# A change to a kernel

A Trainium2 kernel in raw Bass. Each change is traced through the code before it is run; then its result is given, and at the end why.

## The inputs

The reference program's inputs, by name, type and shape:

~~~text
x: float32 [8, 512, 256]
ctx_1024: float32 [8, 512, 256]
L0_attn_Wk: float32 [128, 256]
L0_attn_bk: float32 [128]
L0_attn_Wv: float32 [128, 256]
L0_attn_bv: float32 [128]
L0_attn_Wq: float32 [128, 256]
L0_attn_bq: float32 [128]
L0_attn_Wo: float32 [256, 128]
L0_attn_bo: float32 [256]
L0_xattn_w_q: float32 [256, 256]
L0_xattn_b_q: float32 [256]
L0_xattn_w_k: float32 [256, 256]
L0_xattn_b_k: float32 [256]
L0_xattn_w_v: float32 [256, 256]
L0_xattn_b_v: float32 [256]
L0_xattn_w_o: float32 [256, 256]
L0_xattn_b_o: float32 [256]
L0_ffn_W_qkv: float32 [256, 768]
L0_ffn_b_qkv: float32 [768]
L0_ffn_W_gate: float32 [256, 8]
L0_ffn_b_gate: float32 [8]
L0_ffn_W_experts: float32 [8, 256, 256]
L0_ffn_b_experts: float32 [8, 256]
~~~

## The kernel

This version passes the check below. Parts that the changes do not touch are left out, as marked.

~~~python
from contextlib import ExitStack
import concourse.bass as bass
from concourse import mybir
F32 = mybir.dt.float32
I32 = mybir.dt.int32
F32R = mybir.dt.float32r
ALU = mybir.AluOpType
ACT = mybir.ActivationFunctionType
AX_X = mybir.AxisListType.X
P = 128
B, T, D = 8, 512, 256
DC = D // P
TB = T // P
MEM = 128
H, HD = 16, 16
G, HG = 4, 4
E = 8
TERMS = 3
ROWS = TERMS * HD
VW = HD + 4
SHIFT = 2
SIDES = 2
PAIRS = H // SIDES
HALF = PAIRS // DC
RING = 3
Q_PART = (0, 0, 1)
K_PART = (0, 1, 0)
GATE_W = P // TB
LATE_COLS = D - HG * HD
EPS = 1e-5
DECAY, RATE = 0.99, 0.01
A_AT = [0, 512, 896, 1152]
PHASES = [("C", 0)] + [ph for n in range(B - 1) for ph in (("C", n + 1), ("S", n))] + [("S", B - 1)]
PHASE = {ph: p for p, ph in enumerate(PHASES)}
SLOTS = G * TB
MAX_LEAD = 6
GROUPS = G * len(PHASES)
LIN_FIRST = {"q1": (-23, 0), "k1": (-23, 1), "v1": (-22, 0), "s0": (-22, 1), "s1": (-21, 0), "s23": (-21, 1),
             "o1": (-20, 0), "y01": (-19, 0), "y23": (-19, 1), "kc0": (-18, 0), "cv0": (-18, 0), "x0": (-17, 1),
             "x1": (-16, 0), "qc0": (-15, 0), "cv1": (-15, 1), "kc1": (-14, 1), "qc1": (-7, 1),
             "stats01": (-19, 1), "stats23": (-18, 0), "aggr": (-18, 0), "root": (-18, 0), "apply01": (-18, 1),
             "apply23": (-18, 1),
             "x_bias": (-21, 0), "x1_bias": (-17, 0), "load_xT": (-21, 1), "load_x": (-12, 0), "load_ctx": (-12, 0)}
LIN_SECOND = {"q1": (-13, 1), "k1": (-6, 1), "v1": (-14, 0), "s0": (-5, 1), "s1": (-4, 1), "s23": (-3, 1),
              "o1": (-2, 1), "y01": (-1, 1), "y23": (0, 1), "kc0": (2, 1), "x0": (4, 0), "x1": (5, 0), "qc0": (6, 1),
              "cv0": (3, 1), "cv1": (4, 1), "kc1": (8, 1), "qc1": (10, 1),
              "stats01": (0, 0), "stats23": (1, 0), "aggr": (1, 0), "root": (1, 1), "apply01": (2, 0), "apply23": (2, 1),
              "x_bias": (-4, 0), "x1_bias": (20, 1), "load_xT": (-4, 0), "load_x": (3, 0), "load_ctx": (12, 0)}
LIN_THIRD = {"q1": (-37, 1), "k1": (-36, 1), "v1": (-41, 1), "s0": (-35, 1), "s1": (-34, 1), "s23": (-33, 1),
# ... lines 50 to 52 left out
LIN = {"q1": (-36, 1), "k1": (-33, 1), "v1": (-32, 1), "s0": (-27, 0), "s1": (-25, 0), "s23": (-24, 0),
# ... lines 54 to 56 left out
       "apply23": (-17, 0),
       "x_bias": (-27, 0), "x1_bias": (7, 0), "load_xT": (-31, 0), "load_x": (-17, 1), "load_ctx": (-1, 0)}
MID_LONG = {"hT0": (20, 0), "hT1": (20, 1), "cy0": (21, 1), "cy1": (22, 1), "x2T0": (27, 0), "x2T1": (28, 0),
            "gate": (29, 0), "gateT": (31, 0), "combT": (33, 1), "be0": (36, 0), "be1": (37, 0), "k3c0": (34, 0), "q3c0": (35, 1),
            "v3a": (38, 0), "v3b": (39, 1), "k3c1": (42, 0), "q3c1": (43, 1),
            "stats01": (22, 1), "stats23": (23, 1), "aggr": (24, 0), "root": (24, 1), "apply01": (25, 1),
            "apply23": (26, 0), "g_exp": (32, 0), "choose": (32, 1), "choose_end": (33, 0)}
MID_SHORT = {"hT0": (17, 0), "hT1": (17, 0), "cy0": (17, 0), "cy1": (17, 1), "x2T0": (19, 0), "x2T1": (19, 0),
# ... lines 65 to 68 left out
LAST = {"sum": (3, 0), "stats01": (4, 0), "stats23": (4, 1), "aggr": (5, 0), "root": (5, 1), "apply01": (7, 0),
        "apply23": (8, 0), "out": (9, 0)}
END = {**LAST, "sum": (-1, 0), "stats01": (-1, 1), "stats23": (1, 0), "aggr": (1, 1)}
MOE_LONG = [(33, 1), (35, 0)] + [(s, 1) for s in (36, 37, 40, 44, 45, 46, 47, 48, 49, 52)] + \
           [(53, 0), (55, 0), (56, 0), (57, 1)]
MOE_FIRST = [(24, 1), (25, 1), (28, 0), (29, 1), (30, 1), (31, 0), (31, 1), (32, 1), (33, 0), (33, 1), (35, 1), (36, 1), (37, 0),
             (39, 0), (40, 0), (41, 0)]
MOE_LAST_BUT_ONE = [(33, 1), (35, 0)] + [(s, 1) for s in (36, 37, 39, 40, 41)] + [(43, 0), (44, 0)] + \
                   [(s, 1) for s in (44, 45, 46, 47, 48)] + [(50, 0), (50, 1)]
MOE_LAST = [(24, 1), (25, 1), (28, 1)] + [(s, 1) for s in range(31, 44)]
MOE_ENTRIES = TB * E // 2 + 2
UNITS_LIN = ("q1", "k1", "v1", "s0", "s1", "s23", "o1", "y01", "y23", "x0", "x1", "kc0", "qc0", "cv0", "cv1", "kc1", "qc1")
UNITS_MID = ("hT0", "hT1", "cy0", "cy1", "x2T0", "x2T1", "k3c0", "q3c0", "gate", "gateT", "k3c1", "q3c1", "v3a", "v3b",
             "combT", "be0", "be1")
FIRST_HALF, LAST_HALF = 2 * -23, 2 * (SLOTS * len(PHASES) + 10)
def start_of(kind, n):
    return SLOTS * PHASE[kind, n]
def lin_table(n):
    return LIN_FIRST if n == 0 else LIN_SECOND if n == 1 else {**LIN, **LIN_THIRD} if n == 2 else LIN
def lin_at(task, n):
    slot, half = lin_table(n)[task]
    return 2 * (slot + (start_of("C", n) if n >= 2 else 0)) + half
def mid_at(task, n):
    slot, half = (MID_SHORT if n in (0, B - 1) else MID_LONG)[task]
    return 2 * (slot + start_of("C", n)) + half
def last_at(task, n):
    slot, half = (END if n == B - 1 else LAST)[task]
    return 2 * (slot + start_of("S", n) + SLOTS) + half
def moe_at(n, k):
    table = MOE_FIRST if n == 0 else MOE_LAST if n == B - 1 else MOE_LAST_BUT_ONE if n == B - 2 else MOE_LONG
    slot, half = table[k]
    return 2 * (slot + start_of("C", n)) + half
def wanted(g):
    return g in (G * PHASE["C", 0] + G - 1, G * PHASE["C", B - 1] + G - 1, GROUPS - 1)
def soon(task, n):
    return task in ("hT0", "hT1", "x2T0", "x2T1") and n in (0, B - 1)
def first_out(task, n):
    return soon(task, n) or task in ("k3c0", "q3c0") and n in (0, B - 1)
def quick(k, n):
    return k == 0 and n == 0 or k == 1 and n in (0, B - 1)
def heads_slot(g):
    return 4 * g + (4 if wanted(g) else 6)
def plan_units():
    halves = {t: [] for t in range(FIRST_HALF, LAST_HALF + 1)}
# ... lines 113 to 129 left out
UNITS = plan_units()
ORDER = [unit for t in sorted(UNITS) for unit in UNITS[t]]
PLACE = {unit: u for u, unit in enumerate(ORDER)}
NORM = ("stats01", "stats23", "aggr", "apply23")
EARLY_OUT = ("s0", "s1", "s23", "v1", "y01", "y23", "cv0", "cv1", "cy0", "cy1", "v3a", "v3b", "shift", "gateT")
SPLITS = ("kc0", "kc1", "qc0", "qc1", "k3c0", "k3c1", "q3c0", "q3c1")
def own_signal(task):
    return task in SPLITS or task in ("be0", "be1", "shift", "heads", "gateT", "x2T0", "x2T1") or task.startswith("moe")
TAKEN = {unit: sum(not own_signal(ORDER[v][0]) for v in range(u % 2, u + 1, 2)) for u, unit in enumerate(ORDER)}
ENTRY = {}
# ... lines 140 to 142 left out
def plan_others():
    halves = {e: {t: [] for t in range(FIRST_HALF, LAST_HALF + 1)} for e in ("dve", "pool", "act", "sp")}
    for n in range(B):
        halves["pool"][lin_at("root", n)].append(("root", 0, n))
        halves["pool"][mid_at("root", n)].append(("root", 1, n))
        halves["pool"][last_at("root", n)].append(("root", 2, n))
        for task in ("sum", "apply01", "apply23"):
            halves["pool" if n + 1 < B else "dve"][last_at(task, n)].append((task, 2, n))
        for task in ("apply01", "apply23"):
            halves["dve" if task == "apply23" and quick(0, n) else "act"][lin_at(task, n)].append((task, 0, n))
            halves["dve" if task == "apply23" and quick(1, n) else "act"][mid_at(task, n)].append((task, 1, n))
        for task in ("stats01", "stats23", "aggr"):
            halves["dve"][lin_at(task, n)].append((task, 0, n))
            halves["dve"][mid_at(task, n)].append((task, 1, n))
            halves["dve"][last_at(task, n)].append((task, 2, n))
        for task in ("choose", "choose_end"):
            halves["dve"][mid_at(task, n)].append((task, 1, n))
        halves["act"][mid_at("g_exp", n)].append(("g_exp", 1, n))
        halves["pool"][lin_at("x_bias", n)].append(("x_bias", 0, n))
        halves["pool"][lin_at("x1_bias", n)].append(("x1_bias", 1, n))
        if n + 1 < B:
            for task in ("load_xT", "load_x", "load_ctx"):
                halves["sp"][lin_at(task, n)].append((task, n + 1))
        halves["sp"][last_at("out", n)].append(("out", n))
        for c in range(DC):
            for layer, at, names in (("C", lin_at, ("kc", "qc")), ("S", mid_at, ("k3c", "q3c"))):
                for kind, name in zip("kq", names):
                    halves["sp"][at(f"{name}{c}", n) + 1].append(("stack_" + kind, 2 * PHASE[layer, n] + c))
    for (task, n), k in ENTRY.items():
        t = mid_at(task, n) if task in ("be0", "be1") else moe_at(n, int(task[3:]))
        halves["pool"][t + 1].append((task, 1, n))
    for g in range(GROUPS):
        halves["act"][2 * (4 * g + 4) + 1].append(("oT", g, None))
        halves["sp"][2 * (4 * g - 2) + 1].insert(0, ("shift", g))
    return halves
OTHERS = plan_others()
FIRST = ("wq1", "wk1", "bq1", "bk1")
EARLY = ("wv1", "bv1", "decay", "wo1", "bo1", "ident")
STAGED = ("we", "wqkv3")
def head_tile(i):
    g, n = i // (HG * TB), i % (HG * TB)
    return g, n // (TB * SIDES), n // SIDES % TB, n % SIDES
def decoder(nc, x, xT, ctxT, w, out):
    with ExitStack() as ctx:
        def sb(name, shape, dt=F32):
            return ctx.enter_context(nc.sbuf_tensor(name, shape, dt))
        def sem(name):
            return ctx.enter_context(nc.semaphore(name))
        W = {name: sb("w_" + name, list(ap.shape)) for name, ap in w.items() if name not in STAGED}
        ident = W["ident"]
# ... lines 193 to 201 left out
        v1 = lin[:, 1280:1280 + TB * MEM].rearrange("p (n m) -> p n m", n=TB)
        headsT = lin[:, 0:DC * T].rearrange("p (c t) -> p c t", c=DC)
        o1T = sb("o1T", [P, T])
        combT = o1T[0:E, :]
        gateT = sb("gateT", [P, P])[:]
        x1 = sb("x1", [P, TB, D])
        x1b = sb("x1b", [P, TB, D])
        x2 = sb("x2", [P, 2, TB, D])
        x2T_part = (sb("x2T_hi", [P, DC, T]), sb("x2T_lo", [P, DC, T]))
        part = {n: sb(n + "_parts", [P, 2, T]) for n in "qk"}
        qs = sb("qs", [P, RING, HALF, T])
        ks = sb("ks", [P, RING, HALF, T])
        v2 = [sb(f"v2_{n}", [P, TB, H * VW + 32 - VW]) for n in range(2)]
        probs = sb("probs", [P, 3, SIDES, T])
        oT = sb("oT", [P, T])
# ... lines 217 to 231 left out
        g_e = sb("g_e", [P, TB, E])
        g_s = sb("g_s", [P, 2, TB])
        g_p = sb("g_p", [P, TB, E])
        above = sb("above", [P, TB, E, E])
        tied = sb("tied", [P, TB, E, E])
        rank = sb("rank", [P, TB, E])
        comb = sb("comb", [P, TB, E])
        moe = sb("moe", [P, 2, 512])
        we_part = (sb("we_hi", [P, DC, E * D]), sb("we_lo", [P, DC, E * D]))
        w3_part = (sb("w3_hi", [P, DC, 3 * D]), sb("w3_lo", [P, DC, 3 * D]))
        w3_stage = (heads[:].rearrange("p n d -> p (n d)").rearrange("p (c d) -> p c d", c=DC),
                    moe[:, 0, :].rearrange("p (c d) -> p c d", c=DC))
# ... lines 244 to 246 left out
        sc = ctx.enter_context(nc.psum_tensor("sc", [P, SIDES, 512], F32))
        mx = ctx.enter_context(nc.psum_tensor("mx", [P, 3, 512], F32))
        ms = ctx.enter_context(nc.psum_tensor("ms", [P, 2, 512], F32))
        op = ctx.enter_context(nc.psum_tensor("op", [P, 512], F32))
        w_first, w_in, w_late, we_in = sem("w_first"), sem("w_in"), sem("w_late"), sem("we_in")
        scaled, we_cut, w3_in, w3_cut, fills = sem("scaled"), sem("we_cut"), sem("w3_in"), sem("w3_cut"), sem("fills")
        x_in, xT_in, ctx_in, y_out = sem("x_in"), sem("xT_in"), sem("ctx_in"), sem("y_out")
        stack_in = {"k": sem("stack_k_in"), "q": sem("stack_q_in")}
        shift_in = [sem(f"shift_in{n}") for n in range(2)]
        ms_t = [sem(f"ms_t{n}") for n in range(2)]
        ms_out = [sem(f"ms_out{n}") for n in range(2)]
        max_t, max_out = sem("max_t"), sem("max_out")
        score, exp_out, pv, oT_out = sem("score"), sem("exp_out"), sem("pv"), sem("oT_out")
        part_high = {"k": sem("k_high"), "q": sem("q_high")}
        part_low = {"k": sem("k_low"), "q": sem("q_low")}
# ... lines 262 to 267 left out
        g_step, g_exp = sem("g_step"), sem("g_exp")
        moe_out, acc = sem("moe_out"), sem("acc")
        LN_STEPS = (12, 12, 10)
        G_STEPS = 12
        LATE = tuple(n for n in w if n not in FIRST + EARLY + STAGED)
        block = ctx.enter_context(nc.Block())
        def unit_bank(unit):
            return ms[:, PLACE[unit] % 2, :]
        def wait_unit(eng, *unit):
            eng.wait_ge(ms_t[PLACE[unit] % 2], PLACE[unit] // 2 + 1)
        def wait_unit_out(eng, task, n):
            if task in SPLITS:
                eng.wait_ge(part_low[task[0]], half_stack(task, n) + 1)
            elif task in ("be0", "be1") or task.startswith("moe"):
                eng.wait_ge(moe_out, 2 * ENTRY[task, n] + 2)
            elif task == "shift":
                eng.wait_ge(shift_out, n + 1)
            elif task == "heads":
                eng.wait_ge(heads_out, n + 1)
            elif task == "gateT":
                eng.wait_ge(g_step, G_STEPS * n + 1)
            elif task in ("x2T0", "x2T1"):
                eng.wait_ge(x2_low, DC * n + int(task[3]) + 1)
            else:
                eng.wait_ge(ms_out[PLACE[task, n] % 2], TAKEN[task, n])
        def half_stack(task, n):
            return 2 * PHASE["S" if "3" in task else "C", n] + int(task[-1])
        def stack_of(g):
            return 2 * (g // G) + g % G // 2
        @block.sync
        def _(sp):
            def load(name, n):
                if name == "load_xT":
                    if n >= 1:
                        wait_unit(sp, "k1", n - 1)
                        wait_unit(sp, "v1", n - 1)
                    sp.dma_start(xT_s[:], xT[n:n + 1].rearrange("o (c p) t -> p (o c) t", p=P)).then_inc(xT_in, 16)
                elif name == "load_x":
                    if n >= 1:
                        sp.wait_ge(ln_out[0], TB * n)
                    sp.dma_start(x_s[:], x[n:n + 1].rearrange("o (n p) d -> p (o n) d", p=P)).then_inc(x_in, 16)
                else:
                    if n >= 1:
                        wait_unit(sp, "kc1", n - 1)
                        wait_unit(sp, "cv1", n - 1)
                    sp.dma_start(ctxT_s[:], ctxT[n:n + 1].rearrange("o (c p) t -> p (o c) t", p=P)).then_inc(ctx_in, 16)
            def stack(name, e):
                dst, which = (ks, K_PART) if name == "k" else (qs, Q_PART)
                sp.wait_ge(part_low[name], e + 1)
                if e == 0:
                    sp.wait_ge(fills, 5)
                if e >= RING:
                    sp.wait_ge(score, 2 * 8 * (e - RING + 1))
                    sp.wait_ge(max_t, 32 * (e - RING + 1))
                for side in range(SIDES if (name, e) != ("q", 0) else 1):
                    for r in range(TERMS):
                        at = 64 * side + HD * r
                        sp.dma_start(dst[at:at + HD, e % RING, :, :],
                                     part[name][64 * side:64 * side + 64, which[r], :]).then_inc(stack_in[name], 16)
            def shift(g):
                sp.wait_ge(shift_out, g + 1)
                wide = HG // SIDES
                first = wide * (g % 2)
                for side in range(SIDES):
                    at = 64 * side + ROWS
                    rows = SHIFT * wide * TB
                    sp.dma_start(qs[at:at + SHIFT, stack_of(g) % RING, first:first + wide, :]
                                 .rearrange("a h (n t) -> a (h n) t", n=TB),
                                 shift_r[rows * side:rows * side + rows, g % 2, :]).then_inc(shift_in[g % 2], 16)
            def output(n):
                if n + 1 < B:
                    sp.wait_ge(ln_out[2], TB * (n + 1))
                    sp.dma_start(out[n:n + 1].rearrange("o (n p) d -> p (o n) d", p=P), x2[:, n % 2, :, :]).then_inc(y_out, 16)
                else:
                    for h in range(2):
                        sp.wait_ge(ln_out[2], TB * n + 2 * h + 2)
                        sp.dma_start(out[n:n + 1, 2 * h * P:2 * h * P + 2 * P].rearrange("o (n p) d -> p (o n) d", p=P),
                                     x2[:, n % 2, 2 * h:2 * h + 2, :]).then_inc(y_out, 16)
# ... lines 346 to 353 left out
            for k in range(2):
                sp.dma_start(w3_stage[k], w["wqkv3"][:, :, W3_COLS[k]]).then_inc(w3_in, 16)
            for c in range(DC):
                sp.dma_start(we_stage[c], w["we"][:, c, :]).then_inc(we_in, 16)
            for t in range(FIRST_HALF, LAST_HALF + 1):
                for task, n in OTHERS["sp"][t]:
                    if task == "shift":
                        shift(n)
# ... lines 362 to 369 left out
        def _(pe):
            def mm(dst, lhsT, rhs, first, last):
                return nc.tensor.matmul(dst, lhsT, rhs, start=first, stop=last, skip_group_check=True)
            def busy(times, wide, bank=op):
                a, b = (oT[:, 0:P], oT[:, 0:wide]) if bank is op else (ident[:], W["decay"][:, 0:wide])
                for _ in range(times):
                    mm(bank[:, 0:wide], a, b, True, True)
            def project(dst, wt, src, cols):
                for c in range(DC):
                    last = mm(dst, wt[:, c, cols], src[:, c, :], c == 0, c == DC - 1)
                return last
# ... lines 381 to 410 left out
            def unit(task, n):
# ... lines 412 to 481 left out
                elif task in ("v3a", "v3b"):
# ... lines 483 to 485 left out
                    if n == 0:
                        pe.wait_ge(w3_cut, 4)
                    last = project_part_rows(bank, D, x2T_part, w3_part, slice(2 * D, 3 * D), (2 * h, 2 * h + 1))
                elif task == "gate":
# ... lines 490 to 492 left out
                elif task == "gateT":
                    wait_unit_out(pe, "gate", n)
                    last = nc.tensor.transpose(bank[:, 0:P], gateT, ident[:])
                elif task == "combT":
                    pe.wait_ge(g_step, G_STEPS * (n + 1))
                    for t in range(TB):
                        last = nc.tensor.transpose(bank[0:E, t * P:t * P + P], comb[:, t, :], ident[:])
                elif task in ("be0", "be1"):
                    wait_unit_out(pe, "combT", n)
                    for j in range(2):
                        t = 2 * int(task[2]) + j
                        last = mm(bank[:, j * D:j * D + D], combT[:, t * P:t * P + P], W["be"][:], True, True)
                else:
                    k = int(task[3:])
                    t, pair = k // (E // 2), k % (E // 2)
# ... lines 508 to 515 left out
                last.then_inc(ms_t[u % 2], 1)
            def max_tiles(i):
                g, pair, t, _ = head_tile(i)
                e = stack_of(g)
                if i % 32 == 0:
                    for name in "kq":
                        pe.wait_ge(stack_in[name], 16 * TERMS * SIDES * (e + 1))
                if i >= 2:
                    pe.wait_ge(max_out, i - 1)
                for side in range(SIDES):
                    at = 64 * side
                    mm(mx[:, (i + side) % 3, :], qs[at:at + ROWS, e % RING, 2 * (g % 2) + pair, t * P:t * P + P].bitcast(F32R),
                       ks[at:at + ROWS, e % RING, 2 * (g % 2) + pair, :].bitcast(F32R), True, True).then_inc(max_t, 1)
            def scores(s, h):
                g, kb = s // TB, s % TB
                e = stack_of(g)
                if 2 * s + h >= 1:
                    pe.wait_ge(exp_out, 2 * s + h)
                if kb == 0 and h == 0:
                    pe.wait_ge(shift_in[g % 2], 16 * SIDES * (g // 2 + 1))
                for side in range(SIDES):
                    at = 64 * side
                    last = mm(sc[:, side, :],
                              ks[at:at + ROWS + SHIFT, e % RING, 2 * (g % 2) + h, kb * P:kb * P + P].bitcast(F32R),
                              qs[at:at + ROWS + SHIFT, e % RING, 2 * (g % 2) + h, :].bitcast(F32R), True, True)
                last.then_inc(score, 1)
            def values(s):
                g, kb = s // TB, s % TB
                p = g // G
                pe.wait_ge(exp_out, 2 * s + 2)
                if s % SLOTS == 0:
                    layer, n = PHASES[p]
                    for name in ("cv0", "cv1") if layer == "C" else ("v3a", "v3b"):
                        wait_unit_out(pe, name, n)
                if kb == 0 and g >= 1:
                    pe.wait_ge(oT_out, g)
                for j in range(HG):
                    at = (HG * (g % G) + j) * VW
                    last = mm(op[32 * j:32 * j + 32, :], v2[p % 2][:, kb, at:at + 32],
                              probs[:, (2 * s + j // 2) % 3, j % 2, :], kb == 0, kb == TB - 1)
                last.then_inc(pv, 1)
# ... lines 557 to 590 left out
        def _(act):
            def copy(dst, src, bias=None):
                if bias is None:
                    return nc.scalar.activation(dst, src, ACT.Copy)
                return nc.scalar.activation(dst, src, ACT.Identity, bias=bias, scale=1.0)
            def high(task, n):
                name, c = task[0], int(task[-1])
                e = half_stack(task, n)
                bias = {"kc": W["bk2"], "qc": bq2, "k3": W["bk3"], "q3": bq3}[task[0:2]]
                if e >= 1:
                    act.wait_ge(stack_in[name], 16 * TERMS * SIDES * e)
                wait_unit(act, task, n)
                copy(part[name][:, 0, :].bitcast(F32R), unit_bank((task, n)), bias[:, c:c + 1]).then_inc(part_high[name], 1)
            def take_out(task, n):
                bank = unit_bank((task, n))
                done = ms_out[PLACE[task, n] % 2]
                if task in ("q1", "k1"):
                    if n >= 1:
                        wait_unit(act, "qc1", n - 1)
                    wait_unit(act, task, n)
                    copy(q1T if task == "q1" else k1T, bank, W["b" + task][:, 0:1]).then_inc(done, 1)
                elif task == "o1":
                    wait_unit(act, task, n)
                    copy(o1T[:], bank).then_inc(done, 1)
                elif task in ("x0", "x1"):
                    wait_unit(act, task, n)
                    copy(x1T[:, int(task[1]), :], bank).then_inc(done, 1)
                elif task in ("hT0", "hT1"):
                    wait_unit(act, task, n)
                    copy(headsT[:, int(task[2]), :], bank).then_inc(done, 1)
                elif task in ("x2T0", "x2T1"):
                    wait_unit(act, task, n)
                    copy(x2T_part[0][:, int(task[3]), :].bitcast(F32R), bank).then_inc(x2_high, 1)
                elif task == "gate":
                    wait_unit(act, task, n)
                    copy(gateT, bank[:, 0:P]).then_inc(done, 1)
                elif task == "combT":
                    wait_unit(act, task, n)
                    copy(combT, bank[0:E, :]).then_inc(done, 1)
                elif task in ("be0", "be1"):
                    k = ENTRY[task, n]
                    wait_unit(act, task, n)
                    if k >= 2:
                        act.wait_ge(acc, 2 * (k - 1))
                    copy(moe[:, k % 2, :], bank).then_inc(moe_out, 2)
                elif task.startswith("moe"):
                    k = ENTRY[task, n]
                    t, pair = int(task[3:]) // (E // 2), int(task[3:]) % (E // 2)
                    wait_unit(act, task, n)
                    act.wait_ge(g_step, G_STEPS * (n + 1))
                    if k >= 2:
                        act.wait_ge(acc, 2 * (k - 1))
                    for j in range(2):
                        e = 2 * pair + j
                        nc.scalar.activation(moe[:, k % 2, j * D:j * D + D], bank[:, j * D:j * D + D], ACT.Copy,
                                             scale=comb[:, t, e:e + 1]).then_inc(moe_out, 1)
            def exps(s, h):
                act.wait_ge(score, 2 * s + h + 1)
                if s - 1 + h >= 1:
                    act.wait_ge(pv, s - 1 + h)
                nc.scalar.activation(probs[:, (2 * s + h) % 3, :, :], sc[:], ACT.Exp).then_inc(exp_out, 1)
# ... lines 652 to 678 left out
            for t in range(FIRST_HALF, LAST_HALF + 1):
# ... lines 680 to 707 left out
                if t == lin_at("qc0", 0) + 1:
                    act.wait_ge(part_low["q"], 1)
                    for i in range(TERMS):
                        act.dma_start(qs[64 + HD * i:64 + HD * i + HD, 0, :, :],
                                      part["q"][64:128, Q_PART[i], :]).then_inc(stack_in["q"], 16)
                if t == lin_at("kc1", 0) + 1:
                    act.wait_ge(we_in, 16 * DC)
                    for c in range(DC):
                        copy(we_part[0][:, c, :].bitcast(F32R), we_stage[c]).then_inc(we_cut, 1)
                    for k in range(2):
                        copy(w3_part[0][:, :, W3_COLS[k]].bitcast(F32R), w3_stage[k]).then_inc(w3_cut, 1)
        @block.vector
        def _(dve):
            def low(task, n):
# ... lines 722 to 725 left out
                nc.vector.scalar_tensor_tensor(out=part[name][:, 1, :].bitcast(F32R), in0=unit_bank((task, n)),
                                               scalar=bias[:, c:c + 1], in1=part[name][:, 0, :], op0=ALU.add,
                                               op1=ALU.subtract).then_inc(part_low[name], 1)
            def values_in(dst, task, n, h, bias):
                return nc.vector.tensor_tensor(
# ... lines 731 to 877 left out
            def choose(n):
                def g_wait(k):
                    dve.wait_ge(g_step, G_STEPS * n + k)
                wide = [P, TB, E]
                dve.wait_ge(g_exp, n + 1)
                nc.vector.tensor_reduce(g_s[:, 0, :], g_e[:], AX_X, ALU.add).then_inc(g_step, 1)
                g_wait(4)
                nc.vector.reciprocal(g_s[:, 1, :], g_s[:, 0, :]).then_inc(g_step, 1)
                g_wait(5)
                nc.vector.tensor_tensor(g_p[:], g_e[:],
                                        g_s[:, 1, :].rearrange("p (n o) -> p n o", o=1).broadcast_to(wide),
                                        ALU.mult).then_inc(g_step, 1)
                g_wait(6)
                mine = g_p[:].rearrange("p n (e o) -> p n e o", o=1).broadcast_to([P, TB, E, E])
                theirs = g_p[:].rearrange("p n (o e) -> p n o e", o=1).broadcast_to([P, TB, E, E])
                nc.vector.tensor_tensor(above[:], theirs, mine, ALU.is_gt).then_inc(g_step, 1)
                nc.vector.tensor_tensor(tied[:], theirs, mine, ALU.is_equal).then_inc(g_step, 1)
            def choose_end(n):
                def g_wait(k):
                    dve.wait_ge(g_step, G_STEPS * n + k)
                g_wait(8)
                earlier = W["earlier"][:].rearrange("p (o m) -> p o m", o=1).broadcast_to([P, TB, E * E])
                nc.vector.tensor_tensor(tied[:].rearrange("p n e m -> p n (e m)"),
                                        tied[:].rearrange("p n e m -> p n (e m)"), earlier, ALU.mult) \
                    .then_inc(g_step, 1)
                g_wait(9)
                nc.vector.tensor_tensor(above[:], above[:], tied[:], ALU.add).then_inc(g_step, 1)
                g_wait(10)
                nc.vector.tensor_reduce(rank[:], above[:], AX_X, ALU.add).then_inc(g_step, 1)
                g_wait(11)
                if n >= 1:
                    dve.wait_ge(moe_out, 2 * MOE_ENTRIES * n)
                nc.vector.scalar_tensor_tensor(out=comb[:], in0=rank[:], scalar=2.0, in1=g_p[:],
                                               op0=ALU.is_lt, op1=ALU.mult).then_inc(g_step, 1)
            nc.vector.memset(oT[:], 0.0).then_inc(zeros, 1)
            dve.wait_ge(w_in, 16 * len(EARLY))
            for t in range(FIRST_HALF, LAST_HALF + 1):
                s, h = t // 2, t % 2
                if t == lin_at("kc0", 0) + 1:
                    dve.wait_ge(w_late, 16 * len(LATE))
                    dve.wait_ge(fills, 5)
                if t == 2 * G:
                    dve.wait_ge(w3_cut, 4)
                units = UNITS.get(t - 1, [])
                first = [unit for unit in units if h == 0 and unit[0] in EARLY_OUT or first_out(*unit) or
                         unit[0] == "heads" and wanted(unit[1])]
                sooner = [o for o in OTHERS["dve"][t] if quick(o[1], o[2]) and o[0] in NORM and (h == 0 or o[0] == "apply23")]
# ... lines 925 to 946 left out
        def _(pool):
# ... lines 948 to 1004 left out
            for t in range(FIRST_HALF, LAST_HALF + 1):
                if t == lin_at("x1_bias", 0):
                    pool.wait_ge(w_late, 16 * len(LATE))
                if t == lin_at("kc1", 0) + 1:
                    for c in range(DC):
                        pool.wait_ge(we_cut, DC + c)
                        nc.gpsimd.tensor_tensor(we_part[1][:, c, :].bitcast(F32R), we_stage[c], we_part[0][:, c, :],
                                                ALU.subtract).then_inc(we_cut, 1)
                    pool.wait_ge(w3_cut, 2)
                    for k in range(2):
                        nc.gpsimd.tensor_tensor(w3_part[1][:, :, W3_COLS[k]].bitcast(F32R), w3_stage[k],
                                                w3_part[0][:, :, W3_COLS[k]], ALU.subtract).then_inc(w3_cut, 1)
                for task, k, n in OTHERS["pool"][t]:
                    if task in ("sum", "root", "apply01", "apply23"):
# ... lines 1019 to 1021 left out
def by_chunk(a):
    return a.reshape(DC, P, -1).transpose(1, 0, 2)
def head_rows(a):
    return a.reshape(DC, H // DC // SIDES, SIDES, HD, -1).transpose(0, 2, 3, 1, 4).reshape(D, -1)
def kernel(**inputs):
    import numpy as np
    import concourse.bacc as bacc
    from concourse.bass_utils import run_bass_kernel_spmd as run
    def arr(name):
        return np.asarray(inputs[name])
    def rows(a):
        return np.broadcast_to(a.reshape(1, -1), (P, a.size))
    x, ctx = arr("x"), arr("ctx_1024")
    attn, cross, ffn = "L0_attn_", "L0_xattn_", "L0_ffn_"
    wqkv, bqkv = arr(ffn + "W_qkv"), arr(ffn + "b_qkv")
    lag = np.arange(T)[None, :] - 1 - np.arange(P)[:, None]
    weights = {
        "wq1": by_chunk(arr(attn + "Wq").T), "wk1": by_chunk(arr(attn + "Wk").T), "wv1": by_chunk(arr(attn + "Wv").T),
        "bq1": arr(attn + "bq").reshape(P, 1), "bk1": arr(attn + "bk").reshape(P, 1), "bv1": rows(arr(attn + "bv")),
        "wo1": arr(attn + "Wo").T, "bo1": rows(arr(attn + "bo")),
        "wq2": by_chunk(head_rows(arr(cross + "w_q")).T), "wk2": by_chunk(head_rows(arr(cross + "w_k")).T),
        "wv2": by_chunk(arr(cross + "w_v").T), "wo2": by_chunk(arr(cross + "w_o").T),
        "bq2": head_rows(arr(cross + "b_q")).reshape(DC, P).T, "bk2": head_rows(arr(cross + "b_k")).reshape(DC, P).T,
        "bv2": rows(arr(cross + "b_v")), "bo2": rows(arr(cross + "b_o")),
        "wqkv3": by_chunk(np.concatenate([head_rows(wqkv[:, :D].T).T, head_rows(wqkv[:, D:2 * D].T).T, wqkv[:, 2 * D:]], 1)),
        "bq3": head_rows(bqkv[:D]).reshape(DC, P).T, "bk3": head_rows(bqkv[D:2 * D]).reshape(DC, P).T,
        "bv3": rows(bqkv[2 * D:]),
        "wg": np.pad(by_chunk(arr(ffn + "W_gate")), ((0, 0), (0, 0), (0, P // TB - E))), "bg": rows(arr(ffn + "b_gate")),
        "we": by_chunk(arr(ffn + "W_experts").transpose(1, 0, 2).reshape(D, E * D)),
        "be": arr(ffn + "b_experts"),
        "ident": np.eye(P, dtype=np.float32),
        "decay": np.where(lag >= 0, RATE * DECAY ** np.maximum(lag, 0.0), 0.0).astype(np.float32),
        "earlier": rows((np.arange(E)[None, :] < np.arange(E)[:, None]).astype(np.float32)),
    }
    arrays = {"in_x": x, "in_xT": x.transpose(0, 2, 1), "in_ctxT": ctx.transpose(0, 2, 1)}
    arrays.update({"in_" + n: a for n, a in weights.items()})
    arrays = {n: np.ascontiguousarray(a) for n, a in arrays.items()}
    nc = bacc.Bacc("TRN2", target_bir_lowering=False, num_devices=1)
    ap = {n: nc.dram_tensor(n, a.shape, F32, kind="ExternalInput").ap() for n, a in arrays.items()}
    out = nc.dram_tensor("out_0", x.shape, F32, kind="ExternalOutput").ap()
    decoder(nc, ap["in_x"], ap["in_xT"], ap["in_ctxT"], {n: ap["in_" + n] for n in weights}, out)
    r = run(nc, [arrays], core_ids=[0])
    return r.results[0]["out_0"]
~~~

## The check

Each version is built for the chip and then run in the instruction-level simulator with its race detector on. The run must end, and the outputs must be finite and agree with the reference within bounds. A version can fail by a data race, a semaphore race, a deadlock, NaN or inf, wrong values, a read of memory that it has not written, or a refusal by the build. The simulator fills memory that was never written with NaN and refuses most reads of bytes that still belong to an earlier tile. The race detector takes semaphore waits and drains, with what follows from them, as order. Queue order serves between TensorE's matmuls and transposes, except in the row-tile case below; on another engine it does not order a compute instruction's write after an earlier compute instruction's read, whatever the distance. It also counts as data races, when nothing orders them, two engines on one PSUM bank and 32-partition quadrant, reads included; two matmuls from different row tiles of one tiling mode into one bank and quadrant; and two Pool instructions in which different Q7 cores both read or both write the same 16 partitions, the cores being counted from each operand's start partition. A wait on an engine's compute instruction covers its earlier compute instructions. Most reads of SBUF or PSUM bytes last written under another tensor's name are refused, padding included.

## Change 1, to the kernel above

~~~diff
--- before.py
+++ after.py
@@ -20,9 +20,8 @@
 VW = HD + 4
 SHIFT = 2
 SIDES = 2
-PAIRS = H // SIDES
-HALF = PAIRS // DC
-RING = 3
+WIDE = HG // SIDES
+RING = 5
 Q_PART = (0, 0, 1)
 K_PART = (0, 1, 0)
 GATE_W = P // TB
@@ -37,12 +36,12 @@
 GROUPS = G * len(PHASES)
 LIN_FIRST = {"q1": (-23, 0), "k1": (-23, 1), "v1": (-22, 0), "s0": (-22, 1), "s1": (-21, 0), "s23": (-21, 1),
              "o1": (-20, 0), "y01": (-19, 0), "y23": (-19, 1), "kc0": (-18, 0), "cv0": (-18, 0), "x0": (-17, 1),
-             "x1": (-16, 0), "qc0": (-15, 0), "cv1": (-15, 1), "kc1": (-14, 1), "qc1": (-7, 1),
+             "x1": (-16, 0), "qc0": (-15, 0), "cv1": (-15, 1), "kc1": (-14, 1), "qc1": (-6, 1),
              "stats01": (-19, 1), "stats23": (-18, 0), "aggr": (-18, 0), "root": (-18, 0), "apply01": (-18, 1),
              "apply23": (-18, 1),
              "x_bias": (-21, 0), "x1_bias": (-17, 0), "load_xT": (-21, 1), "load_x": (-12, 0), "load_ctx": (-12, 0)}
-LIN_SECOND = {"q1": (-13, 1), "k1": (-6, 1), "v1": (-14, 0), "s0": (-5, 1), "s1": (-4, 1), "s23": (-3, 1),
-              "o1": (-2, 1), "y01": (-1, 1), "y23": (0, 1), "kc0": (2, 1), "x0": (4, 0), "x1": (5, 0), "qc0": (6, 1),
+LIN_SECOND = {"q1": (-13, 1), "k1": (-5, 1), "v1": (-14, 0), "s0": (-4, 1), "s1": (-3, 0), "s23": (-3, 1),
+              "o1": (-2, 1), "y01": (-1, 1), "y23": (0, 1), "kc0": (1, 1), "x0": (4, 0), "x1": (5, 0), "qc0": (6, 1),
               "cv0": (3, 1), "cv1": (4, 1), "kc1": (8, 1), "qc1": (10, 1),
               "stats01": (0, 0), "stats23": (1, 0), "aggr": (1, 0), "root": (1, 1), "apply01": (2, 0), "apply23": (2, 1),
               "x_bias": (-4, 0), "x1_bias": (20, 1), "load_xT": (-4, 0), "load_x": (3, 0), "load_ctx": (12, 0)}
@@ -57,7 +56,7 @@
        "apply23": (-17, 0),
        "x_bias": (-27, 0), "x1_bias": (7, 0), "load_xT": (-31, 0), "load_x": (-17, 1), "load_ctx": (-1, 0)}
 MID_LONG = {"hT0": (20, 0), "hT1": (20, 1), "cy0": (21, 1), "cy1": (22, 1), "x2T0": (27, 0), "x2T1": (28, 0),
-            "gate": (29, 0), "gateT": (31, 0), "combT": (33, 1), "be0": (36, 0), "be1": (37, 0), "k3c0": (34, 0), "q3c0": (35, 1),
+            "gate": (29, 0), "gateT": (31, 0), "combT": (34, 0), "be0": (36, 0), "be1": (37, 0), "k3c0": (34, 0), "q3c0": (35, 1),
             "v3a": (38, 0), "v3b": (39, 1), "k3c1": (42, 0), "q3c1": (43, 1),
             "stats01": (22, 1), "stats23": (23, 1), "aggr": (24, 0), "root": (24, 1), "apply01": (25, 1),
             "apply23": (26, 0), "g_exp": (32, 0), "choose": (32, 1), "choose_end": (33, 0)}
@@ -167,7 +166,9 @@
         for c in range(DC):
             for layer, at, names in (("C", lin_at, ("kc", "qc")), ("S", mid_at, ("k3c", "q3c"))):
                 for kind, name in zip("kq", names):
-                    halves["sp"][at(f"{name}{c}", n) + 1].append(("stack_" + kind, 2 * PHASE[layer, n] + c))
+                    t, g = at(f"{name}{c}", n), 4 * PHASE[layer, n] + 2 * c
+                    halves["sp"][t + 1].append(("stack_" + kind, g))
+                    halves["sp"][max(t + 1, 2 * 4 * (g + 1 - RING + 1) + 2) if g >= RING else t + 1].append(("stack_" + kind, g + 1))
     for (task, n), k in ENTRY.items():
         t = mid_at(task, n) if task in ("be0", "be1") else moe_at(n, int(task[3:]))
         halves["pool"][t + 1].append((task, 1, n))
@@ -178,7 +179,7 @@
 OTHERS = plan_others()
 FIRST = ("wq1", "wk1", "bq1", "bk1")
 EARLY = ("wv1", "bv1", "decay", "wo1", "bo1", "ident")
-STAGED = ("we", "wqkv3")
+STAGED = ("we", "wqkv3", "be")
 def head_tile(i):
     g, n = i // (HG * TB), i % (HG * TB)
     return g, n // (TB * SIDES), n // SIDES % TB, n % SIDES
@@ -202,15 +203,15 @@
         v1 = lin[:, 1280:1280 + TB * MEM].rearrange("p (n m) -> p n m", n=TB)
         headsT = lin[:, 0:DC * T].rearrange("p (c t) -> p c t", c=DC)
         o1T = sb("o1T", [P, T])
-        combT = o1T[0:E, :]
+        combT = sb("combT", [TERMS * E, T])[:]
         gateT = sb("gateT", [P, P])[:]
         x1 = sb("x1", [P, TB, D])
         x1b = sb("x1b", [P, TB, D])
         x2 = sb("x2", [P, 2, TB, D])
         x2T_part = (sb("x2T_hi", [P, DC, T]), sb("x2T_lo", [P, DC, T]))
         part = {n: sb(n + "_parts", [P, 2, T]) for n in "qk"}
-        qs = sb("qs", [P, RING, HALF, T])
-        ks = sb("ks", [P, RING, HALF, T])
+        qs = sb("qs", [P, RING, WIDE, T])
+        ks = sb("ks", [P, RING, WIDE, T])
         v2 = [sb(f"v2_{n}", [P, TB, H * VW + 32 - VW]) for n in range(2)]
         probs = sb("probs", [P, 3, SIDES, T])
         oT = sb("oT", [P, T])
@@ -232,11 +233,13 @@
         g_e = sb("g_e", [P, TB, E])
         g_s = sb("g_s", [P, 2, TB])
         g_p = sb("g_p", [P, TB, E])
-        above = sb("above", [P, TB, E, E])
-        tied = sb("tied", [P, TB, E, E])
         rank = sb("rank", [P, TB, E])
         comb = sb("comb", [P, TB, E])
         moe = sb("moe", [P, 2, 512])
+        above, tied = (moe[:, 0, k * TB * E * E:(k + 1) * TB * E * E].rearrange("p (n e f) -> p n e f", n=TB, e=E) for k in range(2))
+        comb3 = sb("comb3", [P, TB, TERMS * E])
+        be_part = sb("be_part", [TERMS * E, D])
+        be_stage = moe[0:TERMS * E, 1, 0:D]
         we_part = (sb("we_hi", [P, DC, E * D]), sb("we_lo", [P, DC, E * D]))
         w3_part = (sb("w3_hi", [P, DC, 3 * D]), sb("w3_lo", [P, DC, 3 * D]))
         w3_stage = (heads[:].rearrange("p n d -> p (n d)").rearrange("p (c d) -> p c d", c=DC),
@@ -249,9 +252,10 @@
         ms = ctx.enter_context(nc.psum_tensor("ms", [P, 2, 512], F32))
         op = ctx.enter_context(nc.psum_tensor("op", [P, 512], F32))
         w_first, w_in, w_late, we_in = sem("w_first"), sem("w_in"), sem("w_late"), sem("we_in")
+        be_in, be_cut = sem("be_in"), sem("be_cut")
         scaled, we_cut, w3_in, w3_cut, fills = sem("scaled"), sem("we_cut"), sem("w3_in"), sem("w3_cut"), sem("fills")
         x_in, xT_in, ctx_in, y_out = sem("x_in"), sem("xT_in"), sem("ctx_in"), sem("y_out")
-        stack_in = {"k": sem("stack_k_in"), "q": sem("stack_q_in")}
+        stack_in = {name: [sem(f"stack_{name}_in{n}") for n in range(2)] for name in "kq"}
         shift_in = [sem(f"shift_in{n}") for n in range(2)]
         ms_t = [sem(f"ms_t{n}") for n in range(2)]
         ms_out = [sem(f"ms_out{n}") for n in range(2)]
@@ -268,7 +272,7 @@
         g_step, g_exp = sem("g_step"), sem("g_exp")
         moe_out, acc = sem("moe_out"), sem("acc")
         LN_STEPS = (12, 12, 10)
-        G_STEPS = 12
+        G_STEPS, COMB_STEP = 15, 12
         LATE = tuple(n for n in w if n not in FIRST + EARLY + STAGED)
         block = ctx.enter_context(nc.Block())
         def unit_bank(unit):
@@ -292,8 +296,6 @@
                 eng.wait_ge(ms_out[PLACE[task, n] % 2], TAKEN[task, n])
         def half_stack(task, n):
             return 2 * PHASE["S" if "3" in task else "C", n] + int(task[-1])
-        def stack_of(g):
-            return 2 * (g // G) + g % G // 2
         @block.sync
         def _(sp):
             def load(name, n):
@@ -311,27 +313,27 @@
                         wait_unit(sp, "kc1", n - 1)
                         wait_unit(sp, "cv1", n - 1)
                     sp.dma_start(ctxT_s[:], ctxT[n:n + 1].rearrange("o (c p) t -> p (o c) t", p=P)).then_inc(ctx_in, 16)
-            def stack(name, e):
+            def stack(name, g):
                 dst, which = (ks, K_PART) if name == "k" else (qs, Q_PART)
-                sp.wait_ge(part_low[name], e + 1)
-                if e == 0:
+                first = 32 * (g % 2)
+                sp.wait_ge(part_low[name], g // 2 + 1)
+                if g == 0:
                     sp.wait_ge(fills, 5)
-                if e >= RING:
-                    sp.wait_ge(score, 2 * 8 * (e - RING + 1))
-                    sp.wait_ge(max_t, 32 * (e - RING + 1))
-                for side in range(SIDES if (name, e) != ("q", 0) else 1):
+                if g >= RING:
+                    sp.wait_ge(score, 2 * TB * (g - RING + 1))
+                    sp.wait_ge(max_t, HG * TB * (g - RING + 1))
+                for side in range(SIDES if (name, g) != ("q", 0) else 1):
                     for r in range(TERMS):
                         at = 64 * side + HD * r
-                        sp.dma_start(dst[at:at + HD, e % RING, :, :],
-                                     part[name][64 * side:64 * side + 64, which[r], :]).then_inc(stack_in[name], 16)
+                        src = 64 * side + first
+                        sp.dma_start(dst[at:at + HD, g % RING, :, :],
+                                     part[name][src:src + 32, which[r], :]).then_inc(stack_in[name][g % 2], 16)
             def shift(g):
                 sp.wait_ge(shift_out, g + 1)
-                wide = HG // SIDES
-                first = wide * (g % 2)
                 for side in range(SIDES):
                     at = 64 * side + ROWS
-                    rows = SHIFT * wide * TB
-                    sp.dma_start(qs[at:at + SHIFT, stack_of(g) % RING, first:first + wide, :]
+                    rows = SHIFT * WIDE * TB
+                    sp.dma_start(qs[at:at + SHIFT, g % RING, :, :]
                                  .rearrange("a h (n t) -> a (h n) t", n=TB),
                                  shift_r[rows * side:rows * side + rows, g % 2, :]).then_inc(shift_in[g % 2], 16)
             def output(n):
@@ -355,6 +357,7 @@
                 sp.dma_start(w3_stage[k], w["wqkv3"][:, :, W3_COLS[k]]).then_inc(w3_in, 16)
             for c in range(DC):
                 sp.dma_start(we_stage[c], w["we"][:, c, :]).then_inc(we_in, 16)
+            sp.dma_start(be_stage, w["be"]).then_inc(be_in, 16)
             for t in range(FIRST_HALF, LAST_HALF + 1):
                 for task, n in OTHERS["sp"][t]:
                     if task == "shift":
@@ -496,12 +499,15 @@
                 elif task == "combT":
                     pe.wait_ge(g_step, G_STEPS * (n + 1))
                     for t in range(TB):
-                        last = nc.tensor.transpose(bank[0:E, t * P:t * P + P], comb[:, t, :], ident[:])
+                        last = nc.tensor.transpose(bank[0:TERMS * E, t * P:t * P + P], comb3[:, t, :], ident[:])
                 elif task in ("be0", "be1"):
                     wait_unit_out(pe, "combT", n)
+                    if n == 0:
+                        pe.wait_ge(be_cut, 3)
                     for j in range(2):
                         t = 2 * int(task[2]) + j
-                        last = mm(bank[:, j * D:j * D + D], combT[:, t * P:t * P + P], W["be"][:], True, True)
+                        last = mm(bank[:, j * D:j * D + D], combT[:, t * P:t * P + P].bitcast(F32R), be_part[:].bitcast(F32R),
+                                  True, True)
                 else:
                     k = int(task[3:])
                     t, pair = k // (E // 2), k % (E // 2)
@@ -516,19 +522,17 @@
                 last.then_inc(ms_t[u % 2], 1)
             def max_tiles(i):
                 g, pair, t, _ = head_tile(i)
-                e = stack_of(g)
-                if i % 32 == 0:
+                if i % (HG * TB) == 0:
                     for name in "kq":
-                        pe.wait_ge(stack_in[name], 16 * TERMS * SIDES * (e + 1))
+                        pe.wait_ge(stack_in[name][g % 2], 16 * TERMS * SIDES * (g // 2 + 1))
                 if i >= 2:
                     pe.wait_ge(max_out, i - 1)
                 for side in range(SIDES):
                     at = 64 * side
-                    mm(mx[:, (i + side) % 3, :], qs[at:at + ROWS, e % RING, 2 * (g % 2) + pair, t * P:t * P + P].bitcast(F32R),
-                       ks[at:at + ROWS, e % RING, 2 * (g % 2) + pair, :].bitcast(F32R), True, True).then_inc(max_t, 1)
+                    mm(mx[:, (i + side) % 3, :], qs[at:at + ROWS, g % RING, pair, t * P:t * P + P].bitcast(F32R),
+                       ks[at:at + ROWS, g % RING, pair, :].bitcast(F32R), True, True).then_inc(max_t, 1)
             def scores(s, h):
                 g, kb = s // TB, s % TB
-                e = stack_of(g)
                 if 2 * s + h >= 1:
                     pe.wait_ge(exp_out, 2 * s + h)
                 if kb == 0 and h == 0:
@@ -536,8 +540,8 @@
                 for side in range(SIDES):
                     at = 64 * side
                     last = mm(sc[:, side, :],
-                              ks[at:at + ROWS + SHIFT, e % RING, 2 * (g % 2) + h, kb * P:kb * P + P].bitcast(F32R),
-                              qs[at:at + ROWS + SHIFT, e % RING, 2 * (g % 2) + h, :].bitcast(F32R), True, True)
+                              ks[at:at + ROWS + SHIFT, g % RING, h, kb * P:kb * P + P].bitcast(F32R),
+                              qs[at:at + ROWS + SHIFT, g % RING, h, :].bitcast(F32R), True, True)
                 last.then_inc(score, 1)
             def values(s):
                 g, kb = s // TB, s % TB
@@ -598,7 +602,8 @@
                 e = half_stack(task, n)
                 bias = {"kc": W["bk2"], "qc": bq2, "k3": W["bk3"], "q3": bq3}[task[0:2]]
                 if e >= 1:
-                    act.wait_ge(stack_in[name], 16 * TERMS * SIDES * e)
+                    for signal in stack_in[name]:
+                        act.wait_ge(signal, 16 * TERMS * SIDES * e)
                 wait_unit(act, task, n)
                 copy(part[name][:, 0, :].bitcast(F32R), unit_bank((task, n)), bias[:, c:c + 1]).then_inc(part_high[name], 1)
             def take_out(task, n):
@@ -626,7 +631,7 @@
                     copy(gateT, bank[:, 0:P]).then_inc(done, 1)
                 elif task == "combT":
                     wait_unit(act, task, n)
-                    copy(combT, bank[0:E, :]).then_inc(done, 1)
+                    copy(combT.bitcast(F32R), bank[0:TERMS * E, :]).then_inc(done, 1)
                 elif task in ("be0", "be1"):
                     k = ENTRY[task, n]
                     wait_unit(act, task, n)
@@ -637,7 +642,9 @@
                     k = ENTRY[task, n]
                     t, pair = int(task[3:]) // (E // 2), int(task[3:]) % (E // 2)
                     wait_unit(act, task, n)
-                    act.wait_ge(g_step, G_STEPS * (n + 1))
+                    act.wait_ge(g_step, G_STEPS * n + COMB_STEP)
+                    if n == 0:
+                        act.wait_ge(be_cut, 3)
                     if k >= 2:
                         act.wait_ge(acc, 2 * (k - 1))
                     for j in range(2):
@@ -709,7 +716,7 @@
                     act.wait_ge(part_low["q"], 1)
                     for i in range(TERMS):
                         act.dma_start(qs[64 + HD * i:64 + HD * i + HD, 0, :, :],
-                                      part["q"][64:128, Q_PART[i], :]).then_inc(stack_in["q"], 16)
+                                      part["q"][64:96, Q_PART[i], :]).then_inc(stack_in["q"][0], 16)
                 if t == lin_at("kc1", 0) + 1:
                     act.wait_ge(we_in, 16 * DC)
                     for c in range(DC):
@@ -890,25 +897,37 @@
                 g_wait(6)
                 mine = g_p[:].rearrange("p n (e o) -> p n e o", o=1).broadcast_to([P, TB, E, E])
                 theirs = g_p[:].rearrange("p n (o e) -> p n o e", o=1).broadcast_to([P, TB, E, E])
-                nc.vector.tensor_tensor(above[:], theirs, mine, ALU.is_gt).then_inc(g_step, 1)
-                nc.vector.tensor_tensor(tied[:], theirs, mine, ALU.is_equal).then_inc(g_step, 1)
+                if n >= 1:
+                    dve.wait_ge(acc, 2 * MOE_ENTRIES * n)
+                else:
+                    dve.wait_ge(w3_cut, 4)
+                nc.vector.tensor_tensor(above, theirs, mine, ALU.is_gt).then_inc(g_step, 1)
+                nc.vector.tensor_tensor(tied, theirs, mine, ALU.is_equal).then_inc(g_step, 1)
             def choose_end(n):
                 def g_wait(k):
                     dve.wait_ge(g_step, G_STEPS * n + k)
                 g_wait(8)
                 earlier = W["earlier"][:].rearrange("p (o m) -> p o m", o=1).broadcast_to([P, TB, E * E])
-                nc.vector.tensor_tensor(tied[:].rearrange("p n e m -> p n (e m)"),
-                                        tied[:].rearrange("p n e m -> p n (e m)"), earlier, ALU.mult) \
+                nc.vector.tensor_tensor(tied.rearrange("p n e m -> p n (e m)"),
+                                        tied.rearrange("p n e m -> p n (e m)"), earlier, ALU.mult) \
                     .then_inc(g_step, 1)
                 g_wait(9)
-                nc.vector.tensor_tensor(above[:], above[:], tied[:], ALU.add).then_inc(g_step, 1)
+                nc.vector.tensor_tensor(above, above, tied, ALU.add).then_inc(g_step, 1)
                 g_wait(10)
-                nc.vector.tensor_reduce(rank[:], above[:], AX_X, ALU.add).then_inc(g_step, 1)
+                nc.vector.tensor_reduce(rank[:], above, AX_X, ALU.add).then_inc(g_step, 1)
                 g_wait(11)
                 if n >= 1:
                     dve.wait_ge(moe_out, 2 * MOE_ENTRIES * n)
                 nc.vector.scalar_tensor_tensor(out=comb[:], in0=rank[:], scalar=2.0, in1=g_p[:],
                                                op0=ALU.is_lt, op1=ALU.mult).then_inc(g_step, 1)
+                g_wait(COMB_STEP)
+                if n >= 1:
+                    wait_unit(dve, "combT", n - 1)
+                nc.vector.tensor_copy(comb3[:, :, 0:E].bitcast(F32R), comb[:]).then_inc(g_step, 1)
+                g_wait(COMB_STEP + 1)
+                nc.vector.tensor_tensor(comb3[:, :, E:2 * E].bitcast(F32R), comb[:], comb3[:, :, 0:E],
+                                        ALU.subtract).then_inc(g_step, 1)
+                nc.vector.tensor_copy(comb3[:, :, 2 * E:3 * E].bitcast(F32R), comb3[:, :, 0:E]).then_inc(g_step, 1)
             nc.vector.memset(oT[:], 0.0).then_inc(zeros, 1)
             dve.wait_ge(w_in, 16 * len(EARLY))
             for t in range(FIRST_HALF, LAST_HALF + 1):
@@ -918,6 +937,13 @@
                     dve.wait_ge(fills, 5)
                 if t == 2 * G:
                     dve.wait_ge(w3_cut, 4)
+                    dve.wait_ge(be_in, 16)
+                    nc.vector.tensor_copy(be_part[:].bitcast(F32R), be_stage).then_inc(be_cut, 1)
+                    dve.wait_ge(be_cut, 1)
+                    nc.vector.tensor_scalar(be_stage, be_stage, W["side"][:, 0:1], None, ALU.mult).then_inc(be_cut, 1)
+                    dve.wait_ge(be_cut, 2)
+                    nc.vector.scalar_tensor_tensor(out=be_part[:].bitcast(F32R), in0=be_part[:], scalar=W["side"][:, 1:2],
+                                                   in1=be_stage, op0=ALU.mult, op1=ALU.add).then_inc(be_cut, 1)
                 units = UNITS.get(t - 1, [])
                 first = [unit for unit in units if h == 0 and unit[0] in EARLY_OUT or first_out(*unit) or
                          unit[0] == "heads" and wanted(unit[1])]
@@ -1022,7 +1048,7 @@
 def by_chunk(a):
     return a.reshape(DC, P, -1).transpose(1, 0, 2)
 def head_rows(a):
-    return a.reshape(DC, H // DC // SIDES, SIDES, HD, -1).transpose(0, 2, 3, 1, 4).reshape(D, -1)
+    return a.reshape(DC, 2, WIDE, SIDES, HD, -1).transpose(0, 3, 1, 4, 2, 5).reshape(D, -1)
 def kernel(**inputs):
     import numpy as np
     import concourse.bacc as bacc
@@ -1048,7 +1074,8 @@
         "bv3": rows(bqkv[2 * D:]),
         "wg": np.pad(by_chunk(arr(ffn + "W_gate")), ((0, 0), (0, 0), (0, P // TB - E))), "bg": rows(arr(ffn + "b_gate")),
         "we": by_chunk(arr(ffn + "W_experts").transpose(1, 0, 2).reshape(D, E * D)),
-        "be": arr(ffn + "b_experts"),
+        "be": np.tile(arr(ffn + "b_experts"), (TERMS, 1)),
+        "side": np.repeat(np.array([[0, 1], [0, 1], [1, -1]], np.float32), E, 0),
         "ident": np.eye(P, dtype=np.float32),
         "decay": np.where(lag >= 0, RATE * DECAY ** np.maximum(lag, 0.0), 0.0).astype(np.float32),
         "earlier": rows((np.arange(E)[None, :] < np.arange(E)[:, None]).astype(np.float32)),
~~~

### Trace

1. The hunks in order.
 - Constants: `RING = 5`, `WIDE = HG // SIDES` = 2; a ring slot now holds one group (2 pairs) instead of a half stack (4).
 - Schedule slots move (qc1, k1, s0, s1, kc0, combT). `plan_others` adds two stack entries per half.
 - `STAGED` gains "be"; `combT` becomes its own [24, T] tensor; `qs`, `ks` become [P, 5, 2, T].
 - `above`, `tied` become views of `moe[:, 0, :]`; `comb3`, `be_part`, `be_stage = moe[0:24, 1, 0:256]` are new.
 - Semaphores `be_in`, `be_cut`; `stack_in` is split by group parity; `G_STEPS` 15.
 - `stack`, `shift`, `be0/be1`, `combT`, `max_tiles`, `scores`, `high`, the `moe` take-out, `choose`, `choose_end`, the split of `be` on Vector, `head_rows`, and weights "be" and "side".

2. Space. `qs` and `ks` each went from 3·4·512·4 = 24576 to 5·2·512·4 = 20480 bytes: 8192 freed. `above` and `tied` free 2·1024. Added: `combT` 2048, `comb3` 384, `be_part` 1024; "be" (1024) leaves `W` and "side" adds 8 bytes. Net shrinkage, so space closes.

3. Head layout. New `head_rows` reshapes to (DC, 2, WIDE, SIDES, HD) and transposes to (DC, SIDES, 2, HD, WIDE). Within a chunk the row is side·64 + half·32 + hd·2 + wide. `stack` reads `src = 64*side + 32*(g%2)`, 32 rows, into 16 partitions × 2 × T. Source order (hd, wide) matches destination order (partition, wide). Head index in the chunk is half·4 + wide·2 + side, the same as the old pair·2 + side with pair = 2·half + wide. The old code had 64 rows as (hd, pair). Consistent.

4. Stack counts. Per group and name: 2 sides × 3 terms × 16 = 96 on parity g%2. `max_tiles` waits 96·(g//2+1): g=0 gives 96, g=2 gives 192. For q, g=0, SP issues one side (48) and ScalarE issues the other three into `stack_in["q"][0]`: 96. It reads `part["q"][64:96]`, side 1, half 0, slot 0. Correct.
 Can different increments meet one wait? Group g+2's DMAs need `part_low` of half e+1; `low` is preceded by `high`, which for that half waits for both parities at 96·(e+1), and the Vector subtraction reads high's output. So increments of one parity are separated by a full count.

5. Overwriting `part`. `high` at e waits on both semaphores for 96·e, i.e. groups 2e−2 and 2e−1 landed. Group g=1 for q uses both sides on SP, on parity 1. Closed. Does this create a cycle? Group g+1's stack waits for score 8·(g+1−4), that is group g+1−5 finished. SP order: g+1 goes at `max(t+1, 2*4*(g+1-RING+1)+2)`, with the second operand using 4 slots per group: for g+1 = 5, half 10, i.e. slot 5, after group 0's scores in slots 0–3.

6. First trips. C0 half 0: kc0 at slot −18, g=0,1; kc1 at −14, g=2,3; all below RING. Phase order is C0, C1, S0, so groups 4–7 belong to C1: `kc0` n=1 at slot 1.5, t=3, g=4 at half 4, free; g=5 at max(4, 10)=10. `kc1` n=1 at (8,1): t=17, g=6 at 18, needing score 16, group 1 finished (slot 7, halves up to 15). g=7 at max(18, 26)=26. `qc1` n=1 at (10,1): t=21, g=6 at 22, g=7 at 26. Group 4's max tiles are needed ahead of slot 16. High for the k3c0 of S0 (LONG/SHORT tables) waits for g=7 landed, past half 26; the MID_SHORT line is not printed, so the n=0 slot cannot be checked. For q of S0, as the printed MID_LONG shows for n from 1 to 6: k3c0 at 34 relative to C n, whose S phase starts at start_of("C",n)+32 (C n+1 between, 16 slots, then S n).

7. Middle trip. n=2: C2 is phase 3, start 48. S2 is phase 6, start 96. k3c0 at slot 48+34 = 82, t=164, g = 24; stack at half 165 waits for score 8·20 = groups 0–19 finished, slot 80. Group 19 takes slots 76–79, finished near half 160: fine. g=25: max(165, 8·21+2 = 170)=170. k3c1 at 90, t=180: g=26 at 181; needs group 21 finished (slots 84–87, half 175). g=27 at max(181,186)=186. Before: high of k3c1 at 180 needs g=25 landed, issued at 170. q3c0 at 83.5, t=167: g=24 at 168, g=25 at 170. q3c1 at 91.5, t=183: 184, 186. In SP order these lists interleave with `shift` g at half 2(4g−2)+1: for g=24, half 189; after the stack of g=24. Nothing circles.

8. LIN_SECOND and qc1 moves. Is any half now holding two units? q1 −13.5, k1 −4.5, s0 −3.5, s1 −3, s23 −2.5: distinct. LIN_FIRST qc1 at −5.5 for n=0 against LIN_SECOND n=1 (absolute slots, as `lin_at` adds nothing for n<2): k1 −4.5. No clash. combT at (34,0) shares its half with k3c0 (34,0). `plan_units` appends lists per half, and kc0 and cv0 already share (-18, 0), so sharing is allowed in the schedule; its body is left out.

9. Does sharing break an order between combT and k3c0? They take consecutive `PLACE` values, hence alternating banks. combT on PE waits `G_STEPS*(n+1)`; choose_end at (33,0) plus the new steps on Vector. Vector's choose_end waits for `moe_out` of the previous batch, and `wait_unit(dve,"combT",n-1)`, both earlier. No cycle visible.

10. g_step values. 15n base: transform of gate gives 1..3 (`g_wait(4)` after the first reduce). reduce 4, reciprocal 5, g_p 6, above 7, tied 8, mult 9, add 10, rank 11, comb 12, copy 13, subtract 14, copy 15. `COMB_STEP` 12 covers comb; 15 completes. `G_STEPS*n+1` for gateT stays right. Subtract reads comb3's hi after step 13; the last copy reads it too. Columns: [hi, lo, hi], 24.

11. be split. "be" is tiled three times; side = [0,1],[0,1],[1,−1] each repeated 8 rows: [24, 2]. be_part first = round(be)=hi. be_stage ×= side0: rows 0–15 zero, rows 16–23 be. be_part = hi·side1 + stage: rows 0–15 hi, rows 16–23 be − hi = lo. Product: hi·hi + lo·hi + hi·lo. Correct.

12. Operand shape in that split. `W["side"]` has shape [24, 2] and is created from `list(ap.shape)`. The scalars `W["side"][:, 0:1]` are [24,1] fp32 at partition 0. All operands start at partition 0: one quadrant. "side" is in `LATE`, loaded with `w_late`; Vector waited `16 * len(LATE)` at `lin_at("kc0", 0) + 1`, before half 8. The load loop is left out, but `LATE` is computed over `w`.

13. `be_stage` sits in `moe[.., 1, 0:256]`; is `moe` in use then? `w3_stage[1]` is `moe[:, 0, :]`, the other half. First writer of moe half 1 is the k=1 take-out: "moe" tasks wait `be_cut` 3 for n=0. be0's ScalarE copy has no such wait, but its PE unit waits `be_cut` 3, and `wait_unit` follows that. The first quick moe unit at slot 24 follows half 8. Closed.

14. `above`/`tied` in `moe[:, 0, :]`: 2·4·64 = 512 floats, exactly full. Writes at n=0 wait `w3_cut` 4, i.e. ScalarE copies and both Pool subtractions read the stage. For n≥1 they wait `acc` 2·MOE_ENTRIES·n: Pool consumed all earlier entries (18 per batch, 2 each, matching `acc, 2 * (k - 1)`). Next writer, moe k=18n even: the moe take-out waits `COMB_STEP`, after rank read `above`. be0 follows combT, after step 15. If ENTRY's first is be0, still ordered. Does choose(n)'s wait circle? Batch n−1's last long entry is at slot 57 from C n−1, i.e. 25 into C n (32 slots per batch), before choose at 32.5; for n=1, MOE_FIRST ends at 41 from start 0, C1 starts at 16: 16+32 = 48. For n=B−1, phases C7 then S6 then S7: MID_SHORT's choose is left out, while MOE_LAST starts at 24 and MOE_LAST_BUT_ONE ends at 50 from C6, which is 18 into C7. Pool takes it by the half after, slot 51. choose must lie between 18 and 24 there. Is there room?

15. The gate slot of MID_SHORT is hidden, with x2T at 19, so gate, transpose and choose fall at about 21 or later; even if early, Vector would merely stall until Pool drains, unless the needed `acc` sits behind Vector's own later take-outs. Units before slot 18 are taken out before half 38, ahead of x2T at 19. No cycle.

16. f32r matmul legality: `be_part` and `combT` are written through `.bitcast(F32R)`. The in-place `be_part` reads fp32 and writes F32R at one address, ordered by be_cut 2. `comb3` into transpose is fp32, like `ident`. The transpose output [24, 128] at partition 0 is fp32 in one bank.

17. Write after read on combT: the new copy for n follows be0/be1 of n−1, on PE before combT n, and `wait_unit` covers it. `comb3` overwrite waits combT n−1. The rows ROWS..ROWS+SHIFT of qs at slot g%5 are written by `shift` after `shift_out` g+1; does this wait for group g−5's scores? SP passed stack g's `score` wait earlier in its own queue (step 7). The fill of `ks` shift rows (left out) must cover all 5 slots; `fills` remains 5 and its lines are unchanged by the diff, presumably over the whole tensor.

18. Weighing. Counts, layout, parity and aliases close on printed lines. The riskiest access is `above` on `moe` half 0, closed by `dve.wait_ge(acc, 2 * MOE_ENTRIES * n)` and the take-out's `COMB_STEP` wait. Remaining risk lies in the unprinted schedule and fills. The forecast is a pass.

Verdict before the run: it passes the check (chance of passing: 72 in 100).

### Result

The version passed the check. It also gave the right result on a Trainium2 chip.

## Why change 1 passed

A near version failed with a semaphore race:

~~~text
SemaphoreRace: PE (I-1588) waits for semaphore $115 stack_k_in >= 96, which can be met by SP (I-83) (incremented it to 16), SP (I-84) (incremented it to 32), SP (I-85) (incremented it to 48), SP (I-86) (incremented it to 64), SP (I-87) (incremented it to 80), SP (I-88) (incremented it to 96) and also by SP (I-90) (incremented it to 112), SP (I-91) (incremented it to 128), SP (I-92) (incremented it to 144), SP (I-93) (incremented it to 160), SP (I-94) (incremented it to 176), SP (I-95) (incremented it to 192): on hardware the wait may pass after either.
~~~

From that version to this one (the hunks that bear on the fault; one other is left out):

~~~diff
--- before.py
+++ after.py
@@ -257,5 +256,5 @@
         scaled, we_cut, w3_in, w3_cut, fills = sem("scaled"), sem("we_cut"), sem("w3_in"), sem("w3_cut"), sem("fills")
         x_in, xT_in, ctx_in, y_out = sem("x_in"), sem("xT_in"), sem("ctx_in"), sem("y_out")
-        stack_in = {"k": sem("stack_k_in"), "q": sem("stack_q_in")}
+        stack_in = {name: [sem(f"stack_{name}_in{n}") for n in range(2)] for name in "kq"}
         shift_in = [sem(f"shift_in{n}") for n in range(2)]
         ms_t = [sem(f"ms_t{n}") for n in range(2)]
@@ -329,5 +328,5 @@
                         src = 64 * side + first
                         sp.dma_start(dst[at:at + HD, g % RING, :, :],
-                                     part[name][src:src + 32, which[r], :]).then_inc(stack_in[name], 16)
+                                     part[name][src:src + 32, which[r], :]).then_inc(stack_in[name][g % 2], 16)
             def shift(g):
                 sp.wait_ge(shift_out, g + 1)
@@ -526,5 +525,5 @@
                 if i % (HG * TB) == 0:
                     for name in "kq":
-                        pe.wait_ge(stack_in[name], 16 * TERMS * SIDES * (g + 1))
+                        pe.wait_ge(stack_in[name][g % 2], 16 * TERMS * SIDES * (g // 2 + 1))
                 if i >= 2:
                     pe.wait_ge(max_out, i - 1)
@@ -604,5 +603,6 @@
                 bias = {"kc": W["bk2"], "qc": bq2, "k3": W["bk3"], "q3": bq3}[task[0:2]]
                 if e >= 1:
-                    act.wait_ge(stack_in[name], 2 * 16 * TERMS * SIDES * e)
+                    for signal in stack_in[name]:
+                        act.wait_ge(signal, 16 * TERMS * SIDES * e)
                 wait_unit(act, task, n)
                 copy(part[name][:, 0, :].bitcast(F32R), unit_bank((task, n)), bias[:, c:c + 1]).then_inc(part_high[name], 1)
@@ -717,5 +717,5 @@
                     for i in range(TERMS):
                         act.dma_start(qs[64 + HD * i:64 + HD * i + HD, 0, :, :],
-                                      part["q"][64:96, Q_PART[i], :]).then_inc(stack_in["q"], 16)
+                                      part["q"][64:96, Q_PART[i], :]).then_inc(stack_in["q"][0], 16)
                 if t == lin_at("kc1", 0) + 1:
                     act.wait_ge(we_in, 16 * DC)
~~~

The easiest place to break was the finer stack refill. A half now feeds two groups, and for a half whose refill is free of the ring waits SP can issue both with nothing between them. In the near version all twelve k DMAs of a half raised one `stack_k_in`. The message shows PE (I-1588) waiting for 96, which I-83 to I-88 can meet and so can I-90 to I-95. The reader is likely the `stack_in` wait in `max_tiles` for group 0, the other six likely group 1's.

The rule comes from the message, and the Trainium skill's DMA page agrees: DMAs finish independently, so two in flight on one semaphore can fill a count before the first has landed. That page advises one semaphore per in-flight slot.

Here `.then_inc(stack_in[name][g % 2], 16)` gives the two groups of a half separate counters, and PE waits for `16 * TERMS * SIDES * (g // 2 + 1)`: 96 for groups 0 and 1, 192 for 2 and 3. Group g+2, which shares g's counter, stays behind `part_low` of the next half, whose `high` waits on both counters: `for signal in stack_in[name]`. The `low` wait on `high` is in left-out lines. ScalarE's three DMAs for group 0 of q go to `stack_in["q"][0]`, so that counter also reaches 96.

The trace in hindsight. The forecast was right. Step 4 decided it: 96 per group and parity, with the next half held behind `high`.

Step 6 is false in "S phase starts at start_of("C",n)+32" for n from 1 to 6: C2 starts at 48 and S2 at 96, so it is +48; +32 holds only for n=0 and n=7. Steps 5 and 6 are false in putting the k refill of group 5 at half 10: the `max` applies only `if g >= RING`, and g is 4 there, so that refill is queued at t+1, half 4, where its own `score` and `max_t` waits hold it until group 0 is done. Step 7 used the right 96. Step 8 is false in "q1 −13.5": (-13, 1) is −12.5, and no clash follows.

Step 9's "consecutive `PLACE` values", step 10's "1..3", step 14's `acc` increments, step 15's slots for `MID_SHORT` and step 17's "presumably" for the fills rested on left-out lines or a guess. The simulator pass settles that no deadlock, reported race or unwritten read follows from them there; the chip run gave the right result.

To carry over. When one refill is split into several DMA groups that can be in flight together, check that no two of them raise the same semaphore where a wait counts only one of them, and that the next group's increments of a counter are ordered after the wait for the earlier one or after the increments which that wait counts.
